# A change to a kernel

A Trainium2 kernel in Tile for eight cores. Each change is traced through the code before it is run; then its result is given, and at the end why.

## The inputs

From the reference program:

~~~python
kernel_name = 'mk_recurrent_d1_jaxref_r2_e02a45'
~~~

The reference program's inputs, by name, type and shape, before any split over the cores:

~~~text
L0_attn_x: bfloat16 [2, 4096, 512]
L0_attn_Wk: bfloat16 [64, 512]
L0_attn_bk: bfloat16 [64]
L0_attn_Wv: bfloat16 [512, 512]
L0_attn_bv: bfloat16 [512]
L0_attn_Wq: bfloat16 [64, 512]
L0_attn_bq: bfloat16 [64]
L0_attn_gamma: bfloat16 [512]
L0_attn_beta: bfloat16 [512]
L0_ffn_W_r: bfloat16 [512, 512]
L0_ffn_W_k: bfloat16 [512, 512]
L0_ffn_W_v: bfloat16 [512, 512]
L0_ffn_mu_r: bfloat16 [512]
L0_ffn_mu_k: bfloat16 [512]
~~~

## The kernel

This version passes the check below.

~~~python
from contextlib import ExitStack
import ml_dtypes
import numpy as np
from concourse import mybir, bass
from concourse.libnrt import ArmIdentity, logical_to_physical_core_id
from concourse.kernels.custom_comms.operand import get_peer_info
GROUPS = [list(range(8))]
ALU = mybir.AluOpType
ACT = mybir.ActivationFunctionType
BF = mybir.dt.bfloat16
F32 = mybir.dt.float32
LR = 0.01
EPS = 1e-5
NT = 8
def input_shard_spec():
    c8 = ("core_a", "core_b", "hbm")
    return {
        "L0_attn_x": ("core_a", ("core_b", "hbm"), None),
        "L0_attn_Wv": (c8, None),
        "L0_attn_bv": (c8,),
        "L0_ffn_W_k": (("core_a", "core_b"), "hbm"),
        "L0_ffn_W_r": (c8, None),
        "L0_ffn_W_v": (c8, None),
    }
def core(arm, r):
    base = arm.logical - arm.logical % 8
    return ArmIdentity(logical_to_physical_core_id(base + r, arm.node_id_4), n=128).pa
def const_table():
    t = np.zeros((128, 768), np.float32)
    i = np.arange(128)[:, None]
    j = np.arange(128)[None, :]
    t[:, 0:128] = i == j
    t[:, 128:256] = i < j
    r = i % 64
    c = np.arange(64)[None, :]
    t[:, 256:320] = r == c
    for l in range(6):
        b = 1 << l
        m = -1.0 * ((r // (2 * b) == c // (2 * b)) & (c // b % 2 == 1) & (r // b % 2 == 0))
        t[:, 384 + 64 * l:448 + 64 * l] = m
    t[:, 320:384] = -1.0 * ((r // 2 == c // 2) & (r % 2 == 1) & (c % 2 == 0))
    return t.astype(ml_dtypes.bfloat16)
def core_table():
    t = np.zeros((8, 16), np.float32)
    for k in range(8):
        for r in range(8):
            t[k, r] = (r // 4 == k // 4) and (r % 4 < k % 4)
            t[k, 8 + r] = k % 4 != 0 and r == k - 1
    return t
class Plan:
    LAT = 0.17
    SAME = 0.06
    def __init__(self, slots):
        self.ops, self.writer, self.readers, self.slots = [], {}, {}, slots
    def op(self, eng, dur, fn, r=(), w=(), acq=None, rel=None, at=0.0):
        i = len(self.ops)
        deps = set()
        for k in r:
            if k in self.writer:
                deps.add(self.writer[k])
            self.readers.setdefault(k, []).append(i)
        for k in w:
            if k in self.writer:
                deps.add(self.writer[k])
            deps.update(self.readers.pop(k, ()))
            self.writer[k] = i
        deps.discard(i)
        eng = eng if isinstance(eng, dict) else {eng: dur}
        acq, rel = ([] if q is None else [q] if isinstance(q, str) else list(q) for q in (acq, rel))
        self.ops.append(dict(eng=eng, fn=fn, deps=deps, acq=acq, rel=rel, at=at))
        return i
    def run(self, idle=None, idle_until=0.0):
        ops = self.ops
        n = len(ops)
        succ = [[] for _ in range(n)]
        for i, o in enumerate(ops):
            for d in o["deps"]:
                succ[d].append(i)
        prio = [0.0] * n
        for i in range(n - 1, -1, -1):
            prio[i] = min(ops[i]["eng"].values()) + max([self.LAT + prio[j] for j in succ[i]], default=0.0)
        left = [len(o["deps"]) for o in ops]
        end, where = [0.0] * n, [None] * n
        free = {}
        pool = {t: [0.0] * c for t, c in self.slots.items()}
        ready = [i for i in range(n) if left[i] == 0]
        order = []
        def start(i, e):
            o = ops[i]
            t = max(free.get(e, 0.0), o["at"])
            for d in o["deps"]:
                t = max(t, end[d] + (self.SAME if where[d] == e else self.LAT))
            for q in o["acq"]:
                t = max(t, min(pool[q]) + self.LAT) if pool[q] else 1e9
            return t
        while ready:
            best = {}
            for i in ready:
                e = min(ops[i]["eng"], key=lambda e: start(i, e) + ops[i]["eng"][e])
                best.setdefault(e, []).append((start(i, e), i))
            e = min(best, key=lambda e: min(best[e]))
            t0 = min(best[e])[0]
            assert t0 < 1e8
            t, i = min(((t, i) for t, i in best[e] if t <= t0 + 0.1), key=lambda x: -prio[x[1]])
            o = ops[i]
            if e == "P" and idle:
                while free.get("P", 0.0) < idle_until and t - free.get("P", 0.0) > 0.35:
                    free["P"] = max(free.get("P", 0.0), 0.6) + 0.25
                    idle()
            for q in o["acq"]:
                pool[q].remove(min(pool[q]))
            end[i], where[i] = t + o["eng"][e], e
            free[e] = end[i]
            for q in o["rel"]:
                pool[q].append(end[i])
            ready.remove(i)
            for j in succ[i]:
                left[j] -= 1
                if left[j] == 0:
                    ready.append(j)
            if o["fn"]:
                o["fn"](e) if len(o["eng"]) > 1 else o["fn"]()
            order.append((t, e, i))
        assert len(order) == n
        return max(end)
def kernel(tc, ins, outs):
    nc = tc.nc
    x, out = ins["L0_attn_x"], outs[0]
    V, S, P, T = nc.vector, nc.scalar, nc.gpsimd, nc.tensor
    xf = x[:, :, :].flatten_outer_dims()
    of = out[:, :, :].flatten_outer_dims()
    ctab = nc.inline_tensor(const_table(), name="ctab")
    ktab = nc.inline_tensor(core_table(), name="ktab")
    lo, hi = slice(0, 64), slice(64, 128)
    with ExitStack() as st:
        cp = st.enter_context(tc.sbuf_pool(name="cp", bufs=1))
        wk = st.enter_context(tc.sbuf_pool(name="wk", bufs=2))
        ps = st.enter_context(tc.psum_pool(name="ps", bufs=1))
        def big():
            return ps.tile([128, 512], F32, name="pw", tag="pw", bufs=3)
        def dps():
            return ps.tile([128, 512], F32, name="pd", tag="pd", bufs=3)
        def tps():
            return ps.tile([128, 1024], BF, name="pt", tag="pt", bufs=2)
        def sb(name, shape, dt=BF, tag=None):
            return cp.tile(shape, dt, name=name, tag=tag or name)
        wvx = sb("wvx", [128, 8, 384])
        wx = sb("wx", [128, 8, 776])
        eva = sb("eva", [128, 8, 128])
        evb = sb("evb", [128, 8, 512])
        every = [sb(f"every{i}", [128, 7, 512]) for i in range(NT)]
        cc = st.enter_context(tc.collective(replica_groups=GROUPS, shared_outs=[wvx[:], wx[:], eva[:], evb[:]] + [e[:] for e in every], sems=4 + NT))
        eps = sb("eps", [128, 1], F32)
        V.memset(eps[:], EPS)
        warm = sb("warm", [128, 1], F32)
        S.activation(warm[:], eps[:], ACT.Sqrt)
        xt = sb("xt", [128, NT, 512])
        xv = xf.rearrange("(i p) c -> p i c", p=128)
        for a in (slice(4, 5), slice(5, 6), slice(6, 8), slice(0, 2), slice(2, 4)):
            nc.sync.dma_start(out=xt[:, a, :], in_=xv[:, a, :])
        wkq = sb("wkq", [128, 512])
        wa = sb("wa", [128, 512])
        wb = sb("wb", [64, 512])
        wc = sb("wc", [128, 256])
        ct = sb("ct", [128, 768])
        gam = sb("gam", [4, 128])
        par = sb("par", [12, 128])
        brow = sb("brow", [1, 192])
        nc.scalar.dma_start(out=ct[:, 0:128], in_=ctab[:, 0:128])
        nc.scalar.dma_start(out=gam[:], in_=ins["L0_attn_gamma"][:].rearrange("(a b) -> a b", a=4))
        nc.scalar.dma_start(out=wkq[lo, :], in_=ins["L0_attn_Wq"][:, :])
        nc.scalar.dma_start(out=wkq[hi, :], in_=ins["L0_attn_Wk"][:, :])
        nc.sync.dma_start(out=wa[lo, :], in_=ins["L0_attn_Wv"][:, :])
        nc.sync.dma_start(out=wa[hi, :], in_=ins["L0_ffn_W_r"][:, :])
        nc.sync.dma_start(out=ct[:, 128:768], in_=ctab[:, 128:768])
        nc.sync.dma_start(out=wc[:], in_=ins["L0_ffn_W_k"][:, :])
        nc.sync.dma_start(out=wb[:], in_=ins["L0_ffn_W_v"][:, :])
        pid = nc.sync.partition_id()
        km = sb("km", [128, 16], F32)
        nc.sync.dma_start(out=km[:], in_=ktab[bass.ds(pid, 1), :].partition_broadcast(128))
        E = mybir.EngineType
        st.enter_context(tc.manual_schedule(engines={E.Pool, E.PE, E.Activation, E.DVE}))
        for k, n in enumerate(["L0_attn_beta", "L0_ffn_mu_r", "L0_ffn_mu_k"]):
            P.dma_start(out=par[4 * k:4 * k + 4, :], in_=ins[n][:].rearrange("(a b) -> a b", a=4))
        P.dma_start(out=brow[:, 0:64], in_=ins["L0_attn_bq"][:].unsqueeze(0))
        P.dma_start(out=brow[:, 64:128], in_=ins["L0_attn_bk"][:].unsqueeze(0))
        P.dma_start(out=brow[:, 128:192], in_=ins["L0_attn_bv"][:].unsqueeze(0))
        ident = ct[:, 0:128]
        id2 = ct[:, 256:320]
        xn = sb("xn", [128, NT, 512])
        mv = sb("mv", [128, NT, 2], F32)
        rstd = sb("rstd", [128, NT], F32)
        nmr = sb("nmr", [128, NT], F32)
        r2 = sb("r2", [128, NT], F32)
        xnT = sb("xnT", [128, 4, 1 + 1024])
        kq = sb("kq", [128, NT, 128])
        kqi = sb("kqi", [128, 2, NT, 128])
        nr = sb("nr", [128, NT, 320])
        gc = sb("gc", [128, NT, 64])
        nm = sb("nm", [128, 5, NT, 64])
        tt = sb("tt", [128, 2, NT, 64])
        tf = sb("tf", [128, NT, 128])
        z = sb("z", [128, NT, 192])
        qa = sb("qa", [128, NT, 192])
        am = sb("am", [128, NT, 128])
        rt = sb("rt", [128, 2, 5, 128])
        ah0 = sb("ah0", [128, 128])
        sb0 = sb("sb0", [128, 512])
        xpT = sb("xpT", [128, NT, 128])
        xs = sb("xs", [128, NT, 128])
        ss = sb("ss", [128, 3, 512])
        pya = sb("pya", [128, 128])
        pyb = sb("pyb", [128, 512])
        vt = sb("vt", [128, NT, 512])
        pv1 = sb("pv1", [128, 384])
        pv2 = sb("pv2", [128, 776])
        P.memset(tf[lo, :, hi], 0.0)
        P.memset(pv2[:, 772:776], 0.0)
        gm = sb("gm", [128, 4], F32)
        wkqT = sb("wkqT", [128, 4, 128])
        wkqg = sb("wkqg", [128, 4, 128])
        prm = sb("prm", [128, 12], F32)
        betab = sb("betab", [128, 4, 128])
        bkq = sb("bkq", [128, 128], F32)
        wvp = sb("wvp", [128, 4, 64])
        mu2 = sb("mu2", [128, 256])
        idb = sb("idb", [128, 256])
        bvt = sb("bvt", [128, 8, 64], F32)
        hsel = sb("hsel", [128, 4, 8], F32)
        d0 = sb("d0", [128, 2, 4], F32)
        ones = sb("ones", [1, 128])
        dT = sb("dT", [128, 4, 1024])
        xk = sb("xk", [128, 4, 1024])
        xr = dT
        ka = sb("ka", [128, 4, 1024])
        e1 = sb("e1", [128, 2, 64])
        cm = sb("cm", [128, 2, 3, 64])
        wv4 = wvx[:, :, 0:256].rearrange("p r (c j) -> p c r j", c=4)
        wr4 = wx[:, :, 256:512].rearrange("p r (c j) -> p c r j", c=4)
        wf4 = wx[:, :, 512:768].rearrange("p r (c j) -> p c r j", c=4)
        zt = vt[:, 0, :]
        V.memset(zt, 0.0)
        def wk4(d, cb):
            return wx[:, 2 * d + cb // 2, 128 * (cb % 2):128 * (cb % 2) + 128]
        def heat():
            ph = big()
            T.matmul(ph[:], zt[:, 0:128], zt, start=True, stop=True)
        def cpy(e, o, i):
            if e == "A":
                S.copy(o, i)
            else:
                V.tensor_copy(o, i)
        plan = Plan({"pw": 3, "pd": 3, "pt": 2, "th": 4, "rl": 2, "fn": 2})
        op = plan.op
        def src(k, at):
            op("X" + str(k), 0.0, None, w=[k], at=at)
        for i, at in zip((4, 5, 6, 7, 0, 1, 2, 3), (2.2, 2.9, 4.05, 4.05, 5.05, 5.05, 6.1, 6.1)):
            src(("x", i), at)
        for k, at in (("ct", 2.6), ("gam", 3.1), ("wkq", 5.3), ("par", 5.2), ("brow", 6.3), ("wa", 6.4), ("ct2", 7.0), ("wc", 7.2), ("wb", 7.7), ("km", 9.0)):
            src(k, at)
        cnt = [0]
        def uid():
            cnt[0] += 1
            return ("u", cnt[0])
        def ln(k2):
            b, bx = {}, uid()
            for i in (k2, k2 + 1):
                def f(i=i):
                    b[i] = wk.tile([128, 6], F32, name="bs", bufs=8)
                    V.bn_stats(b[i][:], xt[:, i, :])
                op("D", 0.6, f, r=[("x", i)], w=[("bs", i)])
                op("D", 0.075, lambda i=i: V.bn_aggr(mv[:, i, :], b[i][:]), r=[("bs", i)], w=[("mv", i)])
            a = slice(k2, k2 + 2)
            op("A", 0.19, lambda: S.activation(rstd[:, a], mv[:, a, 1], ACT.Sqrt, bias=eps[:]), r=[("mv", k2), ("mv", k2 + 1), "tbl"], w=[("rs", k2)])
            op("D", 0.08, lambda: V.reciprocal(rstd[:, a], rstd[:, a]), w=[("rs", k2)])
            for k in (k2, k2 + 1):
                op("D", 0.33, lambda k=k: V.tensor_scalar(xn[:, k, :], xt[:, k, :], mv[:, k, 0:1], rstd[:, k:k + 1], ALU.subtract, ALU.mult), r=[("rs", k2), ("x", k)], w=[("xn", k)])
                def tr(k=k):
                    if k % 2 == 0:
                        b["p"] = tps()
                    for cb in range(4):
                        o = 256 * cb + 128 * (k % 2)
                        T.transpose(b["p"][:, o:o + 128], xn[:, k, 128 * cb:128 * cb + 128], ident)
                op("P", 0.36, tr, r=[("xn", k), "ct"], w=[bx], acq="pt" if k % 2 == 0 else None)
            op({"A": 0.91, "D": 0.65}, 0, lambda e: cpy(e, xnT[:, :, 1 + 128 * k2:1 + 128 * (k2 + 2)], b["p"][:].rearrange("p (a b) -> p a b", a=4)), r=[bx], w=[bx, ("xT", k2), ("xT", k2 + 1)], rel="pt")
        def second(h):
            a = slice(4 * h, 4 * h + 4)
            b = {}
            def f():
                b["v"] = wk.tile([128, 4], F32, name="v2")
                V.tensor_tensor(b["v"][:], rstd[:, a], rstd[:, a], ALU.mult)
                V.tensor_tensor(b["v"][:], b["v"][:], mv[:, a, 1], ALU.mult)
            op("D", 0.3, f, r=[("rs", 4 * h), ("rs", 4 * h + 2)], w=[("v2", h)])
            op("A", 0.19, lambda: S.activation(r2[:, a], b["v"][:], ACT.Sqrt, bias=eps[:]), r=[("v2", h), "tbl"], w=[("r2", h)])
            op("D", 0.08, lambda: V.reciprocal(r2[:, a], r2[:, a]), w=[("r2", h)])
        def prep():
            b = {}
            def f():
                b["g"] = tps()
                T.transpose(b["g"][:, 0:4], gam[:], ident[0:4, 0:4])
            op("P", 0.05, f, r=["ct", "gam"], w=["pg"], acq="pt")
            op({"A": 0.06, "D": 0.08}, 0, lambda e: cpy(e, gm[:], b["g"][:, 0:4]), w=["pg", "gm"], rel="pt")
            def f():
                b["k"] = tps()
                for cb in range(4):
                    T.transpose(b["k"][:, 128 * cb:128 * cb + 128], wkq[:, 128 * cb:128 * cb + 128], ident)
            op("P", 0.4, f, r=["ct", "wkq"], w=["pk"], acq="pt")
            op({"A": 0.48, "D": 0.33}, 0, lambda e: cpy(e, wkqT[:], b["k"][:, 0:512].rearrange("p (a b) -> p a b", a=4)), w=["pk", "wkqT"])
            op("D", 0.6, lambda: V.tensor_tensor(wkqg[:], b["k"][:, 0:512].rearrange("p (a b) -> p a b", a=4), gm[:].unsqueeze(2).to_broadcast([128, 4, 128]), ALU.mult), r=["gm"], w=["pk", "wkqg"], rel="pt")
            def f():
                b["q"] = tps()
                T.transpose(b["q"][:, 0:12], par[:], ident[0:12, 0:12])
            op("P", 0.05, f, r=["ct", "par"], w=["pp"], acq="pt")
            op({"A": 0.06, "D": 0.08}, 0, lambda e: cpy(e, prm[:], b["q"][:, 0:12]), w=["pp", "prm"], rel="pt")
            op("G", 0.55, lambda: P.tensor_copy(betab[:], prm[:, 0:4].unsqueeze(2).to_broadcast([128, 4, 128])), r=["prm"], w=["betab"])
            def f():
                b["b"] = dps()
                for cb in range(4):
                    T.matmul(b["b"][:, 0:128], betab[:, cb, :], wkqT[:, cb, :], start=cb == 0, stop=False)
                T.matmul(b["b"][:, 0:128], ones[:], brow[:, 0:128], start=False, stop=True)
            op("P", 0.5, f, r=["betab", "wkqT", "brow", "ones"], w=["pb"], acq="pd")
            op({"A": 0.15, "D": 0.2}, 0, lambda e: cpy(e, bkq[:], b["b"][:, 0:128]), w=["pb", "bkq"], rel="pd")
        def prep_v():
            b = {}
            def f():
                b["p"] = tps()
                for cb in range(4):
                    T.transpose(b["p"][:, 128 * cb:128 * cb + 128], wa[:, 128 * cb:128 * cb + 128], ident)
                b["a"] = b["p"][:, 0:512].rearrange("p (c w j) -> p c w j", c=4, w=2)
            op("P", 0.4, f, r=["ct", "wa"], w=["pa"], acq="pt")
            op({"A": 0.26, "D": 0.2}, 0, lambda e: cpy(e, wvp[:], b["a"][:, :, 0, :]), w=["pa", "wvp"])
            op("D", 0.34, lambda: V.tensor_tensor(pv1[:, 0:256].rearrange("p (c j) -> p c j", c=4), b["a"][:, :, 0, :], gm[:].unsqueeze(2).to_broadcast([128, 4, 64]), ALU.mult), r=["gm"], w=["pa", "pv1"])
            op({"A": 0.26, "D": 0.2}, 0, lambda e: cpy(e, pv2[:, 256:512].rearrange("p (c j) -> p c j", c=4), b["a"][:, :, 1, :]), w=["pa", "pv2r"], rel="pt")
            def f():
                b["b"] = dps()
                for cb in range(4):
                    T.matmul(b["b"][:, 0:64], betab[:, cb, :], wvp[:, cb, :], start=cb == 0, stop=False)
                T.matmul(b["b"][:, 0:64], ones[:], brow[:, 128:192], start=False, stop=True)
            op("P", 0.4, f, r=["betab", "wvp", "brow", "ones"], w=["pbv"], acq="pd")
            def f():
                V.tensor_copy(pv1[:, 256:320], b["b"][:, 0:64])
                V.tensor_tensor(pv1[:, 320:384], b["b"][:, 0:64], pv1[:, 256:320], ALU.subtract)
            op("D", 0.4, f, w=["pbv", "pv1"], rel="pd")
            def f():
                inc = cc.remote_dma_broadcast_einops(wvx[:], pv1[:], remote_sem=cc.sems[0], repeat="R p f -> S p R f")
                cc.wait_inc(cc.sems[0], inc, acquire=[wvx[:]])
            op("G", 0.1, f, r=["pv1"], w=["bc1"])
            op("N1", 3.4, None, r=["bc1"], w=["wvx"])
            op("D", 0.6, lambda: V.tensor_tensor(bvt[:], wvx[:, :, 256:320], wvx[:, :, 320:384], ALU.add), r=["wvx"], w=["bvt"])
        def prep_f():
            b = {}
            def f():
                b["p"] = tps()
                for cb in range(2):
                    T.transpose(b["p"][:, 128 * cb:128 * cb + 128], wc[:, 128 * cb:128 * cb + 128], ident)
                for cb in range(4):
                    T.transpose(b["p"][:, 256 + 64 * cb:320 + 64 * cb], wb[:, 128 * cb:128 * cb + 128], ident[0:64, 0:64])
            op("P", 0.6, f, r=["ct", "wc", "wb"], w=["pf"], acq="pt")
            def f(e):
                cpy(e, pv2[:, 0:256], b["p"][:, 0:256])
                cpy(e, pv2[:, 512:768], b["p"][:, 256:512])
            op({"A": 0.55, "D": 0.4}, 0, f, w=["pf", "pv2"], rel="pt")
            op({"A": 0.1, "D": 0.1}, 0, lambda e: cpy(e, pv2[:, 768:772], xnT[:, :, 1024]), r=[("xT", 7)], w=["pv2"])
            def f():
                inc = cc.remote_dma_broadcast_einops(wx[:], pv2[:], remote_sem=cc.sems[1], repeat="R p f -> S p R f")
                cc.wait_inc(cc.sems[1], inc, acquire=[wx[:]])
            op("G", 0.15, f, r=["pv2", "pv2r", "bc1"], w=["bc2"])
            op("N2", 5.6, None, r=["bc2", "wvx"], w=["wx"])
        def stream(h):
            hs = slice(4 * h, 4 * h + 4)
            ks = range(4 * h, 4 * h + 4)
            b = {}
            for k2 in (4 * h, 4 * h + 2):
                def f(k2=k2):
                    b[k2] = dps()
                    for k in (k2, k2 + 1):
                        for cb in range(4):
                            T.matmul(b[k2][:, 128 * (k % 2):128 * (k % 2) + 128], xnT[:, cb, 1 + 128 * k:129 + 128 * k], wkqg[:, cb, :], start=cb == 0, stop=cb == 3)
                op("P", 0.7, f, r=[("xT", k2), "wkqg"], w=[("pq", k2)], acq="pd")
                for k in (k2, k2 + 1):
                    op("D", 0.26, lambda k=k, k2=k2: V.scalar_tensor_tensor(kq[:, k, :], b[k2][:, 128 * (k % 2):128 * (k % 2) + 128], r2[:, k:k + 1], bkq[:], ALU.mult, ALU.add), r=[("r2", h), "bkq"], w=[("pq", k2), ("kq", k)], rel="pd" if k % 2 else None)
            def f():
                b["t"] = tps()
                b["tr"] = b["t"][:, 0:512].rearrange("p (a b) -> p a b", a=4)
                for k in range(4):
                    T.transpose(b["t"][:, 128 * k:128 * k + 128], kq[:, 4 * h + k, :], ident)
            op("P", 0.35, f, r=[("kq", k) for k in ks], w=[("pt", h)], acq="pt")
            op({"A": 0.48, "D": 0.33}, 0, lambda e: cpy(e, kqi[hi, 0, hs], b["tr"][hi]), r=["kqi0"], w=[("pt", h), ("KT", h)])
            op({"A": 0.48, "D": 0.33}, 0, lambda e: cpy(e, kqi[hi, 1, hs], b["tr"][lo]), r=["kqi0"], w=[("pt", h), ("QT", h)], rel="pt")
            def f():
                b["c"] = dps()
                for k in ks:
                    for u in range(2):
                        a = slice(64 * u, 64 * u + 64)
                        T.matmul(b["c"][a, 64 * (k % 4):64 * (k % 4) + 64], kqi[hi, 0, k, a], kqi[hi, 0, k, a], start=True, stop=True)
            op("P", 0.3, f, r=[("KT", h)], w=[("pc", h)], acq="pd")
            op("A", 0.26, lambda: S.mul(gc[:, hs], b["c"][:, 0:256].rearrange("p (a b) -> p a b", a=4), LR), w=[("pc", h), ("gc", h)], rel="pd")
            def f():
                b["t0"] = wk.tile([128, 2, 4, 64], BF, name="t0", bufs=1)
                V.tensor_tensor(b["t0"][:], gc[:, hs].unsqueeze(1).to_broadcast([128, 2, 4, 64]), ct[:, 320:448].rearrange("p (s j) -> p s j", s=2).unsqueeze(2).to_broadcast([128, 2, 4, 64]), ALU.mult)
                V.tensor_tensor(tt[:, :, hs].rearrange("p s k j -> p s (k j)"), b["t0"][:].rearrange("p s k j -> p s (k j)"), idb[:].unsqueeze(1).to_broadcast([128, 2, 256]), ALU.add)
            op("D", 0.8, f, r=[("gc", h), "idb", "ct2"], w=[("T", h), ("U", h)])
            for l in range(1, 6):
                op("D", 0.2, lambda l=l: V.tensor_tensor(nm[:, l - 1, hs], gc[:, hs], ct[:, 384 + 64 * l:448 + 64 * l].unsqueeze(1).to_broadcast([128, 4, 64]), ALU.mult), r=[("gc", h), "ct2"], w=[("nm", h, l)])
            op({"A": 0.31, "D": 0.2}, 0, lambda e: (S.mul if e == "A" else V.tensor_scalar_mul)(nr[:, hs, 256:320], kq[:, hs, 64:128], LR), r=[("kq", k) for k in ks], w=[("nrk", h)])
            for l in range(1, 6):
                def f(l=l):
                    b["f"] = dps()
                    for k in ks:
                        for u in range(2):
                            a = slice(64 * u, 64 * u + 64)
                            T.matmul(b["f"][a, 64 * (k % 4):64 * (k % 4) + 64], nm[a, l - 1, k, :], tt[a, 0, k, :], start=True, stop=True)
                op("P", 0.34, f, r=[("T", h), ("nm", h, l)], w=[("pf", h)], acq="pd")
                def f(e):
                    b["fn"] = wk.tile([128, 4, 64], BF, name="fn", bufs=2)
                    cpy(e, b["fn"][:], b["f"][:, 0:256].rearrange("p (a b) -> p a b", a=4))
                op({"A": 0.26, "D": 0.33}, 0, f, w=[("pf", h), ("fn", h)], acq="fn", rel="pd")
                def f():
                    b["u"] = dps()
                    for k in ks:
                        for u in range(2):
                            a = slice(64 * u, 64 * u + 64)
                            T.matmul(b["u"][a, 64 * (k % 4):64 * (k % 4) + 64], tt[a, 1, k, :], b["fn"][a, k % 4, :], start=True, stop=True)
                op("P", 0.34, f, r=[("fn", h), ("U", h)], w=[("pu", h)], acq="pd")
                op("D", 0.335, lambda: V.tensor_tensor(tt[:, 0, hs], b["u"][:, 0:256].rearrange("p (a b) -> p a b", a=4), tt[:, 0, hs], ALU.add), w=[("pu", h), ("T", h)], rel="pd")
                def f():
                    b["w"] = dps()
                    for k in ks:
                        for u in range(2):
                            a = slice(64 * u, 64 * u + 64)
                            T.matmul(b["w"][a, 64 * (k % 4):64 * (k % 4) + 64], b["fn"][a, k % 4, :], tt[a, 1, k, :], start=True, stop=True)
                op("P", 0.3, f, r=[("fn", h), ("U", h), ("pu", h)], w=[("pw", h)], acq="pd", rel="fn")
                op("D", 0.335, lambda: V.tensor_tensor(tt[:, 1, hs], b["w"][:, 0:256].rearrange("p (a b) -> p a b", a=4), tt[:, 1, hs], ALU.add), w=[("pw", h), ("U", h)], rel="pd")
            for k2 in (4 * h + 2, 4 * h):
                def f(k2=k2):
                    b["g"] = dps()
                    for k in (k2, k2 + 1):
                        T.matmul(b["g"][:, 256 * (k % 2):256 * (k % 2) + 256], kqi[:, 0, k, :], kqi[:, :, k, :], start=True, stop=True)
                op("P", 0.27, f, r=[("KT", h), ("QT", h)], w=[("pg", h)], acq="pd")
                op("D", 0.6, lambda k2=k2: V.scalar_tensor_tensor(nr[:, k2:k2 + 2, 0:256], b["g"][:].rearrange("p (a b) -> p a b", a=2), LR, mu2[:].unsqueeze(1).to_broadcast([128, 2, 256]), ALU.mult, ALU.mult), r=["mu2"], w=[("pg", h), ("nr", k2)], rel="pd")
            def f():
                b["m"] = dps()
                for k in ks:
                    T.matmul(b["m"][hi, 64 * (k % 4):64 * (k % 4) + 64], nr[lo, k, hi], tt[lo, 0, k, :], start=True, stop=True)
            op("P", 0.3, f, r=[("nr", 4 * h), ("nr", 4 * h + 2), ("T", h)], w=[("pm", h)], acq="pd")
            def f():
                b["fm"] = wk.tile([128, 4, 64], BF, name="fm")
                S.mul(b["fm"][hi], b["m"][hi, 0:256].rearrange("p (a b) -> p a b", a=4), -1.0)
            op("A", 0.26, f, w=[("pm", h), ("fm", h)], rel="pd")
            op({"A": 0.31, "D": 0.2}, 0, lambda e: cpy(e, tf[lo, hs, lo], tt[lo, 0, hs]), r=[("T", h)], w=[("tfa", h)])
            op({"A": 0.31, "D": 0.2}, 0, lambda e: cpy(e, tf[hi, hs, hi], tt[hi, 0, hs]), r=[("T", h)], w=[("tfb", h)])
            def f():
                b["n"] = dps()
                for k in ks:
                    T.matmul(b["n"][hi, 64 * (k % 4):64 * (k % 4) + 64], tt[hi, 1, k, :], b["fm"][hi, k % 4, :], start=True, stop=True)
            op("P", 0.3, f, r=[("fm", h), ("U", h)], w=[("pn", h)], acq="pd")
            op({"A": 0.26, "D": 0.33}, 0, lambda e: cpy(e, tf[hi, hs, lo], b["n"][hi, 0:256].rearrange("p (a b) -> p a b", a=4)), w=[("pn", h), ("tfc", h)], rel="pd")
            tfk = [("tfa", h), ("tfb", h), ("tfc", h), "tf0"]
            for k2 in (4 * h + 2, 4 * h):
                def f(k2=k2):
                    b["z"] = dps()
                    for k in (k2, k2 + 1):
                        T.matmul(b["z"][:, 192 * (k % 2):192 * (k % 2) + 192], tf[:, k, :], nr[:, k, 128:320], start=True, stop=True)
                op("P", 0.2, f, r=tfk + [("nr", k2), ("nrk", h)], w=[("pz", h, k2)], acq="pd")
                op({"A": 0.37, "D": 0.45}, 0, lambda e, k2=k2, z_=b: cpy(e, z[:, k2:k2 + 2, :], z_[("z", k2)][:, 0:384].rearrange("p (a b) -> p a b", a=2)), w=[("pz", h, k2), ("z", k2)], rel="pd")
                o = plan.ops[-2]
                g = o["fn"]
                o["fn"] = lambda g=g, k2=k2: (g(), b.__setitem__(("z", k2), b["z"]))
            def f():
                b["a"] = dps()
                for k in ks:
                    T.matmul(b["a"][:, 64 * (k % 4):64 * (k % 4) + 64], z[:, k, 64:192], kq[:, k, 64:128], start=True, stop=True)
            op("P", 0.2, f, r=[("z", 4 * h), ("z", 4 * h + 2)], w=[("pam", h)], acq="pd")
            op("D", 0.34, lambda: V.tensor_tensor(am[hi, hs, 64:128], id2[hi].unsqueeze(1).to_broadcast([64, 4, 64]), b["a"][hi, 0:256].rearrange("p (a b) -> p a b", a=4), ALU.subtract), r=["am0"], w=[("pam", h), ("am", h)], rel="pd")
            def f():
                b["x"] = dps()
                for k in ks:
                    T.matmul(b["x"][:, 128 * (k % 4):128 * (k % 4) + 128], nr[:, k, 192:320], tf[:, k, :], start=True, stop=True)
            op("P", 0.27, f, r=tfk + [("nrk", h), ("nr", 4 * h), ("nr", 4 * h + 2)], w=[("px", h)], acq="pd")
            op({"A": 0.48, "D": 0.6}, 0, lambda e: cpy(e, xpT[hi, hs], b["x"][hi].rearrange("p (a b) -> p a b", a=4)), r=["xp0"], w=[("px", h), ("xpT", h)], rel="pd")
        def solve2(k2):
            b = {}
            def f():
                b["z"] = dps()
                for k in (k2, k2 + 1):
                    T.matmul(b["z"][:, 192 * (k % 2):192 * (k % 2) + 192], kq[:, k, :], z[:, k, :], start=True, stop=True)
            op("P", 0.2, f, r=[("z", k2)], w=[("pz2", k2)], acq="pd")
            def f():
                pz3 = b["z"][hi, 0:384].rearrange("p (a b) -> p a b", a=2)
                V.tensor_tensor(qa[hi, k2:k2 + 2, 0:128], kqi[hi, 1, k2:k2 + 2, :], pz3[:, :, 0:128], ALU.subtract)
                V.tensor_tensor(qa[hi, k2:k2 + 2, 128:192], id2[hi].unsqueeze(1).to_broadcast([64, 2, 64]), pz3[:, :, 128:192], ALU.subtract)
            op("D", 0.55, f, r=["qa0"], w=[("pz2", k2), ("qa", k2)], rel="pd")
        def group(name, n, mm, reads, acq="pw"):
            b = {}
            for c in range(n):
                def f(c=c):
                    if c == 0:
                        b["p"] = big() if acq == "pw" else dps()
                    mm(b["p"], c, c == 0, c == n - 1)
                op("P", 0.265, f, r=reads(c), w=[name], acq=acq if c == 0 else None)
            return b
        def vproj(i):
            b = group(("pv", i), 4, lambda p, c, s0, s1: T.matmul(p[:], xnT[:, c, 1 + 128 * i:129 + 128 * i], wv4[:, c], start=s0, stop=s1), lambda c: [("xT", i), "wvx", "zt"])
            op("D", 0.66, lambda: V.scalar_tensor_tensor(vt[:, i, :].rearrange("p (r j) -> p r j", r=8), b["p"][:].rearrange("p (r j) -> p r j", r=8), r2[:, i:i + 1], bvt[:], ALU.mult, ALU.add), r=["bvt", ("r2", i // 4)], w=[("pv", i), ("v", i)], rel="pw")
        def kproj(h, d):
            hs = slice(512 * h, 512 * h + 512)
            b = group(("pk", h, d), 4, lambda p, c, s0, s1: T.matmul(p[:], wk4(d, c), xk[:, c, hs], start=s0, stop=s1), lambda c: [("xk", h, c), "xk0", "wx"])
            def f(e):
                b["r"] = wk.tile([128, 512], BF, name="rl", bufs=2)
                if e == "A":
                    S.activation(b["r"][:], b["p"][:], ACT.Relu)
                else:
                    V.tensor_scalar_max(b["r"][:], b["p"][:], 0.0)
            op({"A": 0.48, "D": 0.62}, 0, f, w=[("pk", h, d), ("rl", h, d)], acq="rl", rel="pw")
            def f(e):
                if e == "A":
                    S.activation(ka[:, d, hs], b["r"][:], ACT.Square)
                else:
                    V.tensor_tensor(ka[:, d, hs], b["r"][:], b["r"][:], ALU.mult)
            op({"A": 0.52, "D": 0.335}, 0, f, r=[("rl", h, d)], w=[("ka", h, d)], rel="rl")
        ths = {}
        def rproj(i):
            a = slice(128 * i, 128 * i + 128)
            b = group(("pr", i), 4, lambda p, c, s0, s1: T.matmul(p[:], xr[:, c, a], wr4[:, c], start=s0, stop=s1), lambda c: [("xr", i // 4, c), "xr0", "wx"])
            def f():
                ths[i] = wk.tile([128, 512], BF, name="th", bufs=4)
                S.activation(ths[i][:], b["p"][:], ACT.Tanh, scale=0.5)
            op("A", 0.48, f, r=["tbl"], w=[("pr", i), ("th", i)], rel="pw", acq="th")
            c_ = group(("pkv", i), 4, lambda p, c, s0, s1: T.matmul(p[:], ka[:, c, a], wf4[:, c], start=s0, stop=s1), lambda c: [("ka", i // 4, c), "wx"])
            op("D", 0.66, lambda: V.scalar_tensor_tensor(ths[i][:], ths[i][:], 1.0, c_["p"][:], ALU.add, ALU.mult), w=[("pkv", i), ("th", i)], rel="pw")
            op("A", 0.52, lambda: S.activation(ths[i][:], ths[i][:], ACT.Silu, scale=0.5), w=[("th", i)])
        op("P", 0.0, None, w=["zt"])
        op("G", 0.15, lambda: P.memset(ones[:], 1.0), w=["ones"], at=4.5)
        op("G", 1.75, lambda: P.memset(kqi[lo], 0.0), w=["kqi0"], at=4.5)
        ln(4)
        prep()
        ln(6)
        second(1)
        ln(0)
        ln(2)
        second(0)
        op("D", 0.15, lambda: V.tensor_copy(idb[:].rearrange("p (a b) -> p a b", a=4), id2.unsqueeze(1).to_broadcast([128, 4, 64])), r=["ct2"], w=["idb"])
        op("D", 0.15, lambda: V.tensor_copy(mu2[:].rearrange("p (a b) -> p a b", a=2), ct[:, 128:256].unsqueeze(1).to_broadcast([128, 2, 128])), r=["ct2"], w=["mu2"])
        prep_v()
        prep_f()
        op("A", 1.4, lambda: S.activation(warm[:], r2[:, 0:1], ACT.Silu), r=[("r2", 0), ("r2", 1)], w=["tbl"])
        stream(1)
        stream(0)
        def ms(key, dur, f):
            op("G", dur, f, w=[key])
        ms("tf0", 0.45, lambda: P.memset(tf[lo, :, hi], 0.0))
        ms("am0", 0.9, lambda: P.memset(am[:], 0.0))
        ms("rt0", 1.1, lambda: P.memset(rt[:], 0.0))
        ms("ah0", 0.15, lambda: P.memset(ah0[:], 0.0))
        ms("xp0", 0.9, lambda: P.memset(xpT[lo], 0.0))
        ms("xs0", 0.45, lambda: P.memset(xs[:, :, 0:64], 0.0))
        ms("qa0", 1.3, lambda: P.memset(qa[lo], 0.0))
        ms("ss0", 1.3, lambda: P.memset(ss[lo], 0.0))
        ms("sb0", 0.45, lambda: P.memset(sb0[lo], 0.0))
        for i in (3, 2, 1, 0, 7, 6, 5, 4):
            vproj(i)
        for h in range(2):
            for cb in range(4):
                c0 = 512 * h + (h == 0)
                c1 = 512 * h + 512
                need = [("xT", k) for k in range(4 * h, 4 * h + 4)] + ([("xT", 3)] if h else [])
                op("G", 1.1, lambda cb=cb, c0=c0, c1=c1: P.tensor_tensor(dT[:, cb, c0:c1], xnT[:, cb, c0 + 1:c1 + 1], xnT[:, cb, c0:c1], ALU.subtract), r=need, w=[("xr", h, cb)])
        for t, o, nm_ in ((xk, 8, "xk"), (xr, 4, "xr")):
            for h in range(2):
                hs = slice(512 * h + (h == 0), 512 * h + 512)
                for cb in range(4):
                    keys = dict(r=[("xr", h, cb), "prm"], w=[("xk", h, cb)]) if t is xk else dict(r=["prm"], w=[("xr", h, cb)])
                    op({"A": 0.61, "D": 0.34}, 0, lambda e, t=t, o=o, hs=hs, cb=cb: S.activation(t[:, cb, hs], dT[:, cb, hs], ACT.Copy, scale=prm[:, o + cb:o + 1 + cb]) if e == "A" else V.tensor_scalar(t[:, cb, hs], dT[:, cb, hs], prm[:, o + cb:o + 1 + cb], None, ALU.mult), **keys)
                    op({"G": 1.1, "D": 0.34}, 0, lambda e, t=t, hs=hs, cb=cb: (P if e == "G" else V).tensor_tensor(t[:, cb, hs], t[:, cb, hs], xnT[:, cb, hs], ALU.add), w=[(nm_, h, cb)])
        def f():
            V.tensor_tensor(hsel[:], wx[:, :, 768:772].rearrange("p r c -> p c r"), km[:, 8:16].unsqueeze(1).to_broadcast([128, 4, 8]), ALU.mult)
            with nc.allow_low_precision("one-hot selection"):
                V.tensor_reduce(xnT[:, :, 0], hsel[:], mybir.AxisListType.X, ALU.add)
            V.tensor_tensor(d0[:, 0, :], xnT[:, :, 1], xnT[:, :, 0], ALU.subtract)
            V.tensor_tensor(d0[:, 1, :], d0[:, 0, :], prm[:, 4:8], ALU.mult)
            V.tensor_tensor(d0[:, 0, :], d0[:, 0, :], prm[:, 8:12], ALU.mult)
            V.tensor_tensor(xk[:, :, 0], d0[:, 0, :], xnT[:, :, 0], ALU.add)
            V.tensor_tensor(xr[:, :, 0], d0[:, 1, :], xnT[:, :, 0], ALU.add)
        op("D", 0.85, f, r=["wx", "km", "prm"] + [("xr", 0, c) for c in range(4)] + [("xk", 0, c) for c in range(4)], w=["xk0", "xr0"])
        op("D", 0.1, lambda: V.tensor_copy(rt[hi, :, 4, 64:128], id2[hi].unsqueeze(1).to_broadcast([64, 2, 64])), r=["rt0", "ct2"], w=["rt"])
        sx = {}
        for j in range(3, -1, -1):
            def f(j=j):
                sx["p"] = dps()
                for h in (1, 0):
                    T.matmul(sx["p"][:, 64 * h:64 * h + 64], am[:, 4 * h + j, :], rt[:, h, j + 1, 64:128], start=True, stop=True)
                if j == 0:
                    T.matmul(sx["p"][:, 128:192], rt[:, 0, 1, :], am[:, 0, 64:128], start=True, stop=True)
            op("P", 0.1, f, r=["rt", ("am", 0), ("am", 1)], w=["psx"], acq="pd")
            def f(j=j):
                V.tensor_copy(rt[hi, :, j, 64:128], sx["p"][hi, 0:128].rearrange("p (h b) -> p h b", h=2))
                if j == 0:
                    V.tensor_copy(ah0[hi, 64:128], sx["p"][hi, 128:192])
            op("D", 0.2 if j else 0.3, f, r=["ah0"], w=["psx", "rt"] + (["rt1"] if j == 1 else []), rel="pd")
        def f():
            sx["q"] = dps()
            T.matmul(sx["q"][:, 0:64], ah0[:], rt[:, 1, 0, 64:128], start=True, stop=True)
            T.matmul(sx["q"][:, 64:128], rt[:, 1, 0, :], ah0[:, 64:128], start=True, stop=True)
        op("P", 0.1, f, r=["rt"], w=["psq"], acq="pd")
        op("D", 0.2, lambda: V.tensor_tensor(pya[hi].rearrange("p (a b) -> p a b", a=2), sx["q"][hi, 0:128].rearrange("p (a b) -> p a b", a=2), id2[hi].unsqueeze(1).to_broadcast([64, 2, 64]), ALU.subtract), w=["psq", "pya"], rel="pd")
        def f():
            inc = cc.remote_dma_broadcast_einops(eva[hi], pya[hi], remote_sem=cc.sems[2], repeat="R p f -> S p R f")
            cc.wait_inc(cc.sems[2], inc, acquire=[eva[hi]])
        op("G", 0.1, f, r=["pya", "bc2"], w=["bc3"])
        op("N3", 1.9, None, r=["bc3"], w=["eva"])
        def f():
            sx["x"] = dps()
            for k in range(NT):
                T.matmul(sx["x"][:, 64 * k:64 * k + 64], xpT[:, k, :], rt[:, k // 4, k % 4 + 1, 64:128], start=True, stop=True)
        op("P", 0.35, f, r=["rt1", ("xpT", 0), ("xpT", 1)], w=["psxx"], acq="pd")
        op({"A": 0.48, "D": 0.6}, 0, lambda e: cpy(e, xs[:, :, 64:128], sx["x"][:].rearrange("p (a b) -> p a b", a=8)), r=["xs0"], w=["psxx", "xs"], rel="pd")
        g0 = group("pb0", 4, lambda p, c, s0, s1: T.matmul(p[:], xs[:, 3 - c, :], vt[:, 3 - c, :], start=s0, stop=s1), lambda c: ["xs", ("v", 3 - c)], acq="pd")
        op({"A": 0.48, "D": 0.6}, 0, lambda e: cpy(e, sb0[hi], g0["p"][hi]), r=["sb0"], w=["pb0", "sbv"], rel="pd")
        g1 = group("pb1", 5, lambda p, c, s0, s1: T.matmul(p[:], xs[:, 7 - c, :], vt[:, 7 - c, :], start=s0, stop=s1) if c < 4 else T.matmul(p[:], rt[:, 1, 0, :], sb0[:], start=s0, stop=s1), lambda c: ["xs", ("v", 7 - c)] if c < 4 else ["sbv", "rt"], acq="pd")
        op({"A": 0.48, "D": 0.6}, 0, lambda e: cpy(e, pyb[hi], g1["p"][hi]), w=["pb1", "pyb"], rel="pd")
        def f():
            inc = cc.remote_dma_broadcast_einops(evb[hi], pyb[hi], remote_sem=cc.sems[3], repeat="R p f -> S p R f")
            cc.wait_inc(cc.sems[3], inc, acquire=[evb[hi]])
        op("G", 0.1, f, r=["pyb", "bc3"], w=["bc4"])
        op("N4", 3.0, None, r=["bc4"], w=["evb"])
        op("D", 0.2, lambda: V.tensor_tensor(cm[hi, :, 2], id2[hi].unsqueeze(1).to_broadcast([64, 2, 64]), km[hi, 2:8:4].unsqueeze(2).to_broadcast([64, 2, 64]), ALU.mult), r=["km", "ct2"], w=["cm2"])
        def f():
            for j, (rk, o) in enumerate([(1, 64), (2, 0)]):
                V.scalar_tensor_tensor(e1[hi, j], eva[hi, rk, o:o + 64], km[hi, rk:rk + 1], id2[hi], ALU.mult, ALU.add)
                V.scalar_tensor_tensor(e1[hi, j], eva[hi, 4 + rk, o:o + 64], km[hi, 4 + rk:5 + rk], e1[hi, j], ALU.mult, ALU.add)
        op("D", 1.05, f, r=["eva", "km"], w=["e1"])
        def f():
            sx["c"] = dps()
            T.matmul(sx["c"][hi, 0:64], e1[hi, 0], e1[hi, 1], start=True, stop=True)
        op("P", 0.15, f, r=["e1"], w=["pc0"], acq="pd")
        def f():
            V.tensor_tensor(cm[hi, :, 1], e1[hi, 1].unsqueeze(1).to_broadcast([64, 2, 64]), km[hi, 1:8:4].unsqueeze(2).to_broadcast([64, 2, 64]), ALU.mult)
            V.tensor_tensor(cm[hi, :, 0], sx["c"][hi, 0:64].unsqueeze(1).to_broadcast([64, 2, 64]), km[hi, 0:8:4].unsqueeze(2).to_broadcast([64, 2, 64]), ALU.mult)
        op("D", 0.45, f, r=["e1"], w=["pc0", "cm"], rel="pd")
        bj = [(0, 0), (0, 1), (0, 2), (1, 0), (1, 1), (1, 2)]
        gs = group("psi", 6, lambda p, c, s0, s1: T.matmul(p[hi], cm[hi, bj[c][0], bj[c][1]], evb[hi, 4 * bj[c][0] + bj[c][1], :], start=s0, stop=s1), lambda c: ["evb", "cm", "cm2"], acq="pd")
        op({"A": 0.48, "D": 0.6}, 0, lambda e: cpy(e, ss[hi, 0], gs["p"][hi]), r=["ss0"], w=["psi", ("s", 0)], rel="pd")
        for k2 in (0, 2, 4, 6):
            solve2(k2)
        for h in range(2):
            for d in range(4):
                kproj(h, d)
        for i in range(NT):
            rproj(i)
        def send(i):
            for arm in tc.SwitchCoreId([mybir.EngineType.Pool], n=128):
                r = arm.logical % 8
                if r == 0:
                    n = sum(get_peer_info(core(arm, s), arm.pa).peer_dma_mask.bit_count() for s in range(1, 8))
                    cc.wait_inc(cc.sems[4 + i], n, acquire=[every[i][:]])
                else:
                    info = get_peer_info(arm.pa, core(arm, 0))
                    cc.remote_dma(every[i][:, r - 1], xt[:, i, :], remote_sem=cc.sems[4 + i], pid=info.peer_pid, routing_id=info.peer_routing_id, dma_engine_mask=info.peer_dma_mask)
            ov = of.rearrange("(r i p) c -> i p r c", r=8, i=NT)[i]
            with tc.If(pid == 0):
                nc.sync.dma_start(out=ov[:, 0, :], in_=xt[:, i, :])
                nc.sync.dma_start(out=ov[:, 1:8, :], in_=every[i][:])
        def tail(i):
            k2 = i - i % 2
            if i < 7:
                c_ = group(("pch", i), 2, lambda p, c, s0, s1: T.matmul(p[:], z[:, i, 64:192], vt[:, i, :], start=s0, stop=s1) if c == 0 else T.matmul(p[:], qa[:, i, 64:192], ss[:, i % 3, :], start=s0, stop=s1), lambda c: [("z", k2), ("v", i)] if c == 0 else [("qa", k2), ("s", i % 3)], acq="pd")
                op({"A": 0.48, "D": 0.6}, 0, lambda e: cpy(e, ss[hi, (i + 1) % 3, :], c_["p"][hi]), r=["ss0"], w=[("pch", i), ("s", (i + 1) % 3)], rel="pd")
            y_ = group(("py", i), 2, lambda p, c, s0, s1: T.matmul(p[:], z[:, i, 0:128], vt[:, i, :], start=s0, stop=s1) if c == 0 else T.matmul(p[:], qa[:, i, 0:128], ss[:, i % 3, :], start=s0, stop=s1), lambda c: [("z", k2), ("v", i)] if c == 0 else [("qa", k2), ("s", i % 3)], acq="pd")
            op("D", 0.62, lambda: V.tensor_tensor(xn[:, i, :], y_["p"][:], xn[:, i, :], ALU.add), w=[("py", i), ("xn", i)], rel="pd")
            op("D", 0.335, lambda: V.tensor_tensor(ths[i][:], xn[:, i, :], ths[i][:], ALU.mult), r=[("xn", i)], w=[("th", i)])
            op("D", 0.335, lambda: V.tensor_tensor(xt[:, i, :], ths[i][:], xt[:, i, :], ALU.add), r=[("th", i)], w=[("x", i)], rel="th")
            op("G", 0.5, lambda: send(i), r=[("x", i)] + ([("sent", i - 1)] if i else []), w=[("sent", i)])
            op("Q", 2.95, None, r=[("sent", i)])
        for i in range(NT):
            tail(i)
        plan.run(heat, 16.0)
~~~

## The check

Each version is built for the chip and then run in the instruction-level simulator with its race detector on. The run must end, and the outputs must be finite and agree with the reference within bounds. A version can fail by a data race, a semaphore race, a deadlock, NaN or inf, wrong values, a read of memory that it has not written, or a refusal by the build. The simulator fills memory that was never written with NaN and refuses most reads of bytes that still belong to an earlier tile. Tile gives a tile its slot at its first write; tiles of one tag take their slots in the order in which the code first writes them, while other ready work may be reordered; a deadlock over slots is found when the kernel is built.

## Change 1, to the kernel above

~~~diff
--- before.py
+++ after.py
@@ -51,7 +51,7 @@
     LAT = 0.17
     SAME = 0.06
     def __init__(self, slots):
-        self.ops, self.writer, self.readers, self.slots = [], {}, {}, slots
+        self.ops, self.writer, self.readers, self.slots, self.bonus = [], {}, {}, slots, 0.0
     def op(self, eng, dur, fn, r=(), w=(), acq=None, rel=None, at=0.0):
         i = len(self.ops)
         deps = set()
@@ -67,7 +67,7 @@
         deps.discard(i)
         eng = eng if isinstance(eng, dict) else {eng: dur}
         acq, rel = ([] if q is None else [q] if isinstance(q, str) else list(q) for q in (acq, rel))
-        self.ops.append(dict(eng=eng, fn=fn, deps=deps, acq=acq, rel=rel, at=at))
+        self.ops.append(dict(eng=eng, fn=fn, deps=deps, acq=acq, rel=rel, at=at, bonus=self.bonus))
         return i
     def run(self, idle=None, idle_until=0.0):
         ops = self.ops
@@ -79,6 +79,7 @@
         prio = [0.0] * n
         for i in range(n - 1, -1, -1):
             prio[i] = min(ops[i]["eng"].values()) + max([self.LAT + prio[j] for j in succ[i]], default=0.0)
+        prio = [p + o["bonus"] for p, o in zip(prio, ops)]
         left = [len(o["deps"]) for o in ops]
         end, where = [0.0] * n, [None] * n
         free = {}
@@ -104,8 +105,8 @@
             t, i = min(((t, i) for t, i in best[e] if t <= t0 + 0.1), key=lambda x: -prio[x[1]])
             o = ops[i]
             if e == "P" and idle:
-                while free.get("P", 0.0) < idle_until and t - free.get("P", 0.0) > 0.35:
-                    free["P"] = max(free.get("P", 0.0), 0.6) + 0.25
+                while free.get("P", 0.0) < idle_until and t - free.get("P", 0.0) > 0.45:
+                    free["P"] = max(free.get("P", 0.0), 0.6) + 0.43
                     idle()
             for q in o["acq"]:
                 pool[q].remove(min(pool[q]))
@@ -273,8 +274,14 @@
             a = slice(k2, k2 + 2)
             op("A", 0.19, lambda: S.activation(rstd[:, a], mv[:, a, 1], ACT.Sqrt, bias=eps[:]), r=[("mv", k2), ("mv", k2 + 1), "tbl"], w=[("rs", k2)])
             op("D", 0.08, lambda: V.reciprocal(rstd[:, a], rstd[:, a]), w=[("rs", k2)])
+            op("D", 0.08, lambda: V.scalar_tensor_tensor(nmr[:, a], mv[:, a, 0], -1.0, rstd[:, a], ALU.mult, ALU.mult), r=[("rs", k2)], w=[("nmr", k2)])
             for k in (k2, k2 + 1):
-                op("D", 0.33, lambda k=k: V.tensor_scalar(xn[:, k, :], xt[:, k, :], mv[:, k, 0:1], rstd[:, k:k + 1], ALU.subtract, ALU.mult), r=[("rs", k2), ("x", k)], w=[("xn", k)])
+                def f(e, k=k):
+                    if e != "A":
+                        (V if e == "D" else P).tensor_scalar(xn[:, k, :], xt[:, k, :], mv[:, k, 0:1], rstd[:, k:k + 1], ALU.subtract, ALU.mult)
+                    else:
+                        S.activation(xn[:, k, :], xt[:, k, :], ACT.Identity, bias=nmr[:, k:k + 1], scale=rstd[:, k:k + 1])
+                op({"D": 0.33, "A": 0.71, "G": 1.55}, 0, f, r=[("nmr", k2), ("x", k)], w=[("xn", k)])
                 def tr(k=k):
                     if k % 2 == 0:
                         b["p"] = tps()
@@ -306,7 +313,13 @@
                     T.transpose(b["k"][:, 128 * cb:128 * cb + 128], wkq[:, 128 * cb:128 * cb + 128], ident)
             op("P", 0.4, f, r=["ct", "wkq"], w=["pk"], acq="pt")
             op({"A": 0.48, "D": 0.33}, 0, lambda e: cpy(e, wkqT[:], b["k"][:, 0:512].rearrange("p (a b) -> p a b", a=4)), w=["pk", "wkqT"])
-            op("D", 0.6, lambda: V.tensor_tensor(wkqg[:], b["k"][:, 0:512].rearrange("p (a b) -> p a b", a=4), gm[:].unsqueeze(2).to_broadcast([128, 4, 128]), ALU.mult), r=["gm"], w=["pk", "wkqg"], rel="pt")
+            def f(e):
+                if e == "A":
+                    for cb in range(4):
+                        S.activation(wkqg[:, cb, :], b["k"][:, 128 * cb:128 * cb + 128], ACT.Copy, scale=gm[:, cb:cb + 1])
+                    return
+                V.tensor_tensor(wkqg[:], b["k"][:, 0:512].rearrange("p (a b) -> p a b", a=4), gm[:].unsqueeze(2).to_broadcast([128, 4, 128]), ALU.mult)
+            op({"A": 1.0, "D": 0.6}, 0, f, r=["gm"], w=["pk", "wkqg"], rel="pt")
             def f():
                 b["q"] = tps()
                 T.transpose(b["q"][:, 0:12], par[:], ident[0:12, 0:12])
@@ -401,7 +414,7 @@
                 V.tensor_tensor(tt[:, :, hs].rearrange("p s k j -> p s (k j)"), b["t0"][:].rearrange("p s k j -> p s (k j)"), idb[:].unsqueeze(1).to_broadcast([128, 2, 256]), ALU.add)
             op("D", 0.8, f, r=[("gc", h), "idb", "ct2"], w=[("T", h), ("U", h)])
             for l in range(1, 6):
-                op("D", 0.2, lambda l=l: V.tensor_tensor(nm[:, l - 1, hs], gc[:, hs], ct[:, 384 + 64 * l:448 + 64 * l].unsqueeze(1).to_broadcast([128, 4, 64]), ALU.mult), r=[("gc", h), "ct2"], w=[("nm", h, l)])
+                op({"D": 0.2, "G": 0.63}, 0, lambda e, l=l: (V if e == "D" else P).tensor_tensor(nm[:, l - 1, hs], gc[:, hs], ct[:, 384 + 64 * l:448 + 64 * l].unsqueeze(1).to_broadcast([128, 4, 64]), ALU.mult), r=[("gc", h), "ct2"], w=[("nm", h, l)])
             op({"A": 0.31, "D": 0.2}, 0, lambda e: (S.mul if e == "A" else V.tensor_scalar_mul)(nr[:, hs, 256:320], kq[:, hs, 64:128], LR), r=[("kq", k) for k in ks], w=[("nrk", h)])
             for l in range(1, 6):
                 def f(l=l):
@@ -532,20 +545,6 @@
         op("P", 0.0, None, w=["zt"])
         op("G", 0.15, lambda: P.memset(ones[:], 1.0), w=["ones"], at=4.5)
         op("G", 1.75, lambda: P.memset(kqi[lo], 0.0), w=["kqi0"], at=4.5)
-        ln(4)
-        prep()
-        ln(6)
-        second(1)
-        ln(0)
-        ln(2)
-        second(0)
-        op("D", 0.15, lambda: V.tensor_copy(idb[:].rearrange("p (a b) -> p a b", a=4), id2.unsqueeze(1).to_broadcast([128, 4, 64])), r=["ct2"], w=["idb"])
-        op("D", 0.15, lambda: V.tensor_copy(mu2[:].rearrange("p (a b) -> p a b", a=2), ct[:, 128:256].unsqueeze(1).to_broadcast([128, 2, 128])), r=["ct2"], w=["mu2"])
-        prep_v()
-        prep_f()
-        op("A", 1.4, lambda: S.activation(warm[:], r2[:, 0:1], ACT.Silu), r=[("r2", 0), ("r2", 1)], w=["tbl"])
-        stream(1)
-        stream(0)
         def ms(key, dur, f):
             op("G", dur, f, w=[key])
         ms("tf0", 0.45, lambda: P.memset(tf[lo, :, hi], 0.0))
@@ -557,6 +556,27 @@
         ms("qa0", 1.3, lambda: P.memset(qa[lo], 0.0))
         ms("ss0", 1.3, lambda: P.memset(ss[lo], 0.0))
         ms("sb0", 0.45, lambda: P.memset(sb0[lo], 0.0))
+        plan.bonus = 12.0
+        ln(4)
+        prep()
+        ln(6)
+        second(1)
+        plan.bonus = 4.0
+        ln(0)
+        ln(2)
+        second(0)
+        op("D", 0.15, lambda: V.tensor_copy(idb[:].rearrange("p (a b) -> p a b", a=4), id2.unsqueeze(1).to_broadcast([128, 4, 64])), r=["ct2"], w=["idb"])
+        op("D", 0.15, lambda: V.tensor_copy(mu2[:].rearrange("p (a b) -> p a b", a=2), ct[:, 128:256].unsqueeze(1).to_broadcast([128, 2, 128])), r=["ct2"], w=["mu2"])
+        plan.bonus = 16.0
+        prep_v()
+        prep_f()
+        plan.bonus = 0.0
+        op("A", 1.4, lambda: S.activation(warm[:], r2[:, 0:1], ACT.Silu), r=[("r2", 0), ("r2", 1)], w=["tbl"])
+        plan.bonus = 9.0
+        stream(1)
+        plan.bonus = 4.0
+        stream(0)
+        plan.bonus = 0.0
         for i in (3, 2, 1, 0, 7, 6, 5, 4):
             vproj(i)
         for h in range(2):
@@ -670,7 +690,7 @@
             op("D", 0.335, lambda: V.tensor_tensor(ths[i][:], xn[:, i, :], ths[i][:], ALU.mult), r=[("xn", i)], w=[("th", i)])
             op("D", 0.335, lambda: V.tensor_tensor(xt[:, i, :], ths[i][:], xt[:, i, :], ALU.add), r=[("th", i)], w=[("x", i)], rel="th")
             op("G", 0.5, lambda: send(i), r=[("x", i)] + ([("sent", i - 1)] if i else []), w=[("sent", i)])
-            op("Q", 2.95, None, r=[("sent", i)])
+            op("Q", 2.95, None, r=[("sent", i)], w=["q"])
         for i in range(NT):
             tail(i)
         plan.run(heat, 16.0)
~~~

### Trace

**Step 1. The diff in order.**
- `Plan.__init__`, `op`, `run`: a `bonus` per op is added to `prio` after the critical-path pass.
- Idle loop: threshold 0.35 becomes 0.45 and step 0.25 becomes 0.43. This touches tag `pw` through `heat`.
- `ln`: a new op writes `nmr[:, a]`, and `xn` may be made on D, A or G.
- `prep`: `wkqg` may be made by four ScalarE activations reading a `pt` bank.
- `stream`: `nm` may be made on G.
- The calls to `ln`, `prep`, `second`, `prep_v`, `prep_f`, the table op and `stream` move below the `ms` memsets, with bonuses of 12, 4, 16, 0, 9 and 4.
- `Q` ops now write key `"q"`, which chains them.

**Step 2. Does the bonus break a dependency?** `left` and `deps` still decide what is ready. `prio` is used only in `min(..., key=lambda x: -prio[x[1]])`, among ready ops starting within 0.1. The bonus is added after the backward loop, so it does not spread to predecessors. It permutes ready work only. Semaphores come from the emitted order, which still follows `deps`.

**Step 3. `nmr`.** It is declared as `sb("nmr", [128, NT], F32)`. The new op computes mean · -1 · rstd. It reads `("rs", k2)`, whose last writer is the reciprocal, so `rstd` is already inverted. The mean comes from `bn_aggr`, on which the Sqrt depends through both `("mv", ...)` keys. For k2=4 the slice is columns 4:6, and for k2=2 it is 2:4. `xn` reads `("nmr", k2)`, so both scalars are ready on every engine choice.

**Step 4. `xn` on three engines.** D and G compute (x - mean)·rstd. A computes Identity(rstd·x - mean·rstd), the same value up to rounding. The Trainium skill gives ACTIVATE as `func(scale * in + bias)` with [128,1] pointer operands, and all operands are in SBUF. On G both pointer scalars are F32 and no operand is in PSUM. `f(e, k=k)` is called as `fn(e)` because the dict has three engines, so k is bound.

**Step 5. Can the transposes reverse if `xn` 5 finishes before `xn` 4?** `b["p"]` is made by the even k. Both transposes write `bx`, so the odd one depends on the even one. The order holds.

**Step 6. `wkqg` on A.** Each cb reads `b["k"][:, 128cb:128cb+128]`, scaled by `gm[:, cb:cb+1]`. The four pieces cover all of [128, 4, 128]. ScalarE may read bf16 from PSUM, and the writes go to SBUF. The op writes `pk` after the `wkqT` copy, which also writes `pk`, so the two evacuations are ordered and `pt` is released last.

**Step 7. `nm` on G.** Inputs `gc` and `ct` are in SBUF and the output is SBUF. The lambda is `lambda e, l=l`. The writes for l=1..5 go to planes 0..4, and the matmuls read `("nm", h, l)`. No Pool operand is in PSUM.

**Step 8. The moved memsets.** In the earlier order `stream` read `"am0"`, `"tf0"` and `"xp0"` before any op had written them. Those reads were registered in `readers`, and the later `ms` then depended on the stream ops. So `P.memset(am[:], 0.0)` was planned after the subtraction into `am[hi, hs, 64:128]`. In the new order `ms` writes the key first, and `am`, `tfk` and `xpT` ops wait for it. The change therefore makes `am` keep its computed block. `am[lo]` and `am[hi, :, 0:64]` are zero before `psx` reads all 128 partitions. `tf[lo, :, hi]` and `xpT[lo]` are likewise zeroed first. `rt0`, `ah0`, `xs0`, `qa0`, `ss0` and `sb0` were already written before their readers.

**Step 9. Does live `am` expose bad data further on?** `rt[hi, :, 4, 64:128]` is set to the identity after `rt0`; each j from 3 to 0 multiplies by `am`. `pya` is the product minus the identity, and `e1` adds `id2` back. Only `hi` partitions are sent and received, and `cm[hi]` planes 0..2 are all written before `psi`. No unwritten read appears.

**Step 10. Pool waits.** `bc1` emits the broadcast and then `wait_inc` on Pool. G work emitted later stalls behind that wait. The send precedes the wait on the same queue, all cores share this order, and `pv1` depends only on ops emitted earlier. No cross-core cycle forms. `bc1`→`bc2`→`bc3`→`bc4` remain chained, and semaphores 0..3 keep one use each.

**Step 11. `heat` and `pw`.** `heat` takes a `pw` slot outside the plan. If three `vproj` banks were full with their D readers not yet emitted, `heat` would wait for one. A cycle needs a bonus-favoured D op ahead of those readers that depends on a PE op behind `heat`. Planning takes the earliest start first, and `heat` fires only when P is idle over 0.45 before 16.0. A `vproj` reader that D could start before that point is emitted first. D would have to pass over three readers throughout. The wider threshold and larger step also make fewer calls. This is narrow but not closed by a line.

**Step 12. `pd` slots held by `tail`.** `pch` and `py` take `pd` at c=0 while c=1 waits for `("s", ...)`, and `psi` also needs `pd`. Three such early groups would starve `psi` and trip `assert t0 < 1e8`. The new `w=["q"]` raises early tails, but it also raises `kproj(0)` and `rproj(0)`, which lie further upstream and so rank above them, and `psi` as well. The stream ops have their own bonus. The exact choice depends on the whole simulated timetable, which cannot be completed here. This stays a possible build failure.

**Step 13. `Q` chain and table order.** Engine Q ops have no function and only lengthen the priorities. The Silu op writes `"tbl"` after all Sqrt readers are registered, so it still follows them.

**Step 14. Weighing.** No data error is found, and the reordered memsets repair an inverted dependency. The riskiest new access is `xn` through `nmr` on another engine, closed by `r=[("nmr", k2), ("x", k)]`. The remaining risk is slot starvation in the new schedule (steps 11 and 12), which is possible rather than certain. The forecast is a pass.

Verdict before the run: it passes the check (chance of passing: 71 in 100).

### Result

The version passed the check.

## Why change 1 passed

A near version read memory that it had not written, or went out of bounds:

~~~text
concourse.bass_interp.WorkerFailure: Worker process crashed during simulation: 1 (exit code 1), 2 (exit code 1), 3 (exit code 1), 5 (exit code 1), 6 (exit code 1), 8 (exit code 1)
Worker 1 raised RuntimeError: Attempt to read data for sbuf tensor am_172 (id: 45) accessed memory that's partially uninitialized
(The other workers' errors are in this exception's `raised`, and on stderr.)
~~~

From that version to this one (the hunks that bear on the fault; 2 others are left out):

~~~diff
--- before.py
+++ after.py
@@ -546,5 +546,16 @@
         op("G", 0.15, lambda: P.memset(ones[:], 1.0), w=["ones"], at=4.5)
         op("G", 1.75, lambda: P.memset(kqi[lo], 0.0), w=["kqi0"], at=4.5)
-        plan.bonus = 8.0
+        def ms(key, dur, f):
+            op("G", dur, f, w=[key])
+        ms("tf0", 0.45, lambda: P.memset(tf[lo, :, hi], 0.0))
+        ms("am0", 0.9, lambda: P.memset(am[:], 0.0))
+        ms("rt0", 1.1, lambda: P.memset(rt[:], 0.0))
+        ms("ah0", 0.15, lambda: P.memset(ah0[:], 0.0))
+        ms("xp0", 0.9, lambda: P.memset(xpT[lo], 0.0))
+        ms("xs0", 0.45, lambda: P.memset(xs[:, :, 0:64], 0.0))
+        ms("qa0", 1.3, lambda: P.memset(qa[lo], 0.0))
+        ms("ss0", 1.3, lambda: P.memset(ss[lo], 0.0))
+        ms("sb0", 0.45, lambda: P.memset(sb0[lo], 0.0))
+        plan.bonus = 12.0
         ln(4)
         prep()
@@ -562,20 +573,9 @@
         plan.bonus = 0.0
         op("A", 1.4, lambda: S.activation(warm[:], r2[:, 0:1], ACT.Silu), r=[("r2", 0), ("r2", 1)], w=["tbl"])
-        plan.bonus = 6.0
+        plan.bonus = 9.0
         stream(1)
         plan.bonus = 4.0
         stream(0)
         plan.bonus = 0.0
-        def ms(key, dur, f):
-            op("G", dur, f, w=[key])
-        ms("tf0", 0.45, lambda: P.memset(tf[lo, :, hi], 0.0))
-        ms("am0", 0.9, lambda: P.memset(am[:], 0.0))
-        ms("rt0", 1.1, lambda: P.memset(rt[:], 0.0))
-        ms("ah0", 0.15, lambda: P.memset(ah0[:], 0.0))
-        ms("xp0", 0.9, lambda: P.memset(xpT[lo], 0.0))
-        ms("xs0", 0.45, lambda: P.memset(xs[:, :, 0:64], 0.0))
-        ms("qa0", 1.3, lambda: P.memset(qa[lo], 0.0))
-        ms("ss0", 1.3, lambda: P.memset(ss[lo], 0.0))
-        ms("sb0", 0.45, lambda: P.memset(sb0[lo], 0.0))
         for i in (3, 2, 1, 0, 7, 6, 5, 4):
             vproj(i)
~~~

The easiest place to break is `am`. The `psx` matmuls read `am[:, 4 * h + j, :]` on all 128 partitions, but the subtraction fills only `am[hi, hs, 64:128]`; the rest comes from `P.memset(am[:], 0.0)`. `psx` lists `("am", 0)` and `("am", 1)`, not `"am0"`.

The deciding rule is in `Plan.op`: a read takes a dependency only if `k in self.writer`, and a later write takes the registered readers as dependencies. In the near version `stream(1)` and `stream(0)` came before the `ms` calls, so `r=["am0"]` bound nothing. The memset had to follow both subtractions, and nothing ordered it before `psx`. The message names `am_172`, "partially uninitialized". Only the `psx` ops read `am`, so one of them met it before the memset.

Now `ms("am0", ...)` precedes the streams: memset, subtraction, `psx` is a chain of dependencies in the plan.

The kernel before the change had the same late memset. As it passed, its schedule likely put the memset ahead of `psx` (order not printed). By the code that memset also erased the computed blocks, which the check evidently tolerated.

On a chip. No chip run of this version is shown, and a pass in the simulator leaves that open.

The trace in hindsight. The forecast was right. Step 8 decided it: it traced `readers` and `writer` through `op`, saw that the old order put the memset after the subtraction, and found the new chain. It noted the erased block but not the second effect, a `psx` read before the memset, which is what the near run hit.

Step 10 is false in "G work emitted later stalls behind that wait": `cc.wait_inc` by default executes nothing and holds no engine; later accesses to the `acquire=` buffers wait. Step 14 names `xn` through `nmr` as the riskiest new access; what failed in the near run was the read of `am` by `psx`, an access that the change did not add.

The pass settles the doubts in steps 11 and 12, which rested on a timetable not worked out: no `pw` or `pd` starvation occurred.

To carry over. When calls that register ops in such a plan are moved, check for each key whose readers need what its writer writes that this writer is registered before its readers; a read registered first gets no dependency and turns the later memset into a write after it.
